# A change to a kernel

A Trainium2 kernel in raw Bass. Each change is traced through the code before it is run; then its result is given, and at the end why.

## The inputs

From the reference program:

~~~python
kernel_name = 'mk_gnn_resnorm_d4_gnn_r8_d339b7'
~~~

The reference program's inputs, by name, type and shape:

~~~text
x: float32 [6250, 128]
src: int32 [106250]
dst: int32 [106250]
edge_type_4: int32 [106250]
edge_weight1: float32 [106250, 1]
node_type_3: int32 [6250]
L0_gnn_W: float32 [128, 128]
L0_gnn_W_self: float32 [128, 128]
L0_gnn_a_in: float32 [4, 64]
L0_gnn_a_out: float32 [4, 64]
L0_gnn_bias: float32 [128]
L0_gnn_ln_gamma: float32 [128]
L0_gnn_ln_beta: float32 [128]
L1_gnn_W_in: float32 [3, 128, 128]
L1_gnn_b_in: float32 [3, 128]
L1_gnn_Wk: float32 [2, 3, 128, 128]
L1_gnn_bk: float32 [2, 3, 128]
L1_gnn_Wq: float32 [2, 3, 128, 128]
L1_gnn_bq: float32 [2, 3, 128]
L1_gnn_Wv: float32 [2, 3, 128, 128]
L1_gnn_bv: float32 [2, 3, 128]
L1_gnn_Wa: float32 [2, 3, 128, 128]
L1_gnn_ba: float32 [2, 3, 128]
L1_gnn_a_rel: float32 [2, 4, 4, 32, 32]
L1_gnn_m_rel: float32 [2, 4, 4, 32, 32]
L1_gnn_mu: float32 [2, 4, 4]
L1_gnn_skip: float32 [2, 3]
L2_gnn_W: float32 [128, 128]
L2_gnn_b: float32 [128]
L3_gnn_edge_w: float32 [1, 128]
L3_gnn_edge_b: float32 [128]
L3_gnn_w1: float32 [128, 128]
L3_gnn_b1: float32 [128]
L3_gnn_w2: float32 [128, 128]
L3_gnn_b2: float32 [128]
L3_gnn_res_w: float32 [128, 128]
L3_gnn_res_b: float32 [128]
L3_gnn_eps: float32 [1]
L3_gnn_gamma: float32 [128]
L3_gnn_beta: float32 [128]
~~~

## The kernel

This version passes the check below. Parts that the changes do not touch are left out, as marked.

~~~python
from contextlib import ExitStack
import concourse.bass as bass
from concourse import mybir
P = 128
N = 6250
E = 106250
D = 128
H = 4
HD = D // H
R = 4
T = 3
NB = -(-N // P)
NP = NB * P
EC = -(-E // (P * 16)) * 16
NT = 880
assert (P * EC + NB * (P - 1)) // P <= NT and P * EC >= E
NTP = 896
TB = NTP // 32
CH = 8
NI = NT // CH // 2
EI = EC // CH // 2
BIG = 1.0e30
RW = 4
# ... lines 24 to 31 left out
ds = bass.ds
# ... lines 33 to 70 left out
def old(c, by=2):
# ... lines 72 to 104 left out
def load_inputs(nc, g, a):
    with Space(nc, "ld") as s:
        loaded, made, chain, cast = s.sem("loaded"), s.sem("made"), s.sem("chain"), s.sem("cast")
        keys = s.sb("keys", [P, 3, EC], I32)
        types = s.sb("types", [P, NB], I32)
        lo = s.sb("lo", [P, EC], I32)
        hi = s.sb("hi", [P, EC], I32)
        full = E // EC
        block = s.block()
        @block.sync
        def _(sp):
# ... lines 116 to 118 left out
            for k, src in enumerate((a.src, a.dst, a.edge_type)):
                sp.dma_start(keys[0:full, k, :], src[0:full * EC].rearrange("(p c) -> p c", c=EC)).then_inc(loaded, 16)
                sp.dma_start(keys[full:full + 1, k, 0:E - full * EC],
                             src[full * EC:E].rearrange("(p c) -> p c", p=1)).then_inc(loaded, 16)
            w = a.edge_weight.rearrange("e o -> (e o)")
            sp.dma_start(g.EW[0:full, :], w[0:full * EC].rearrange("(p c) -> p c", c=EC)).then_inc(loaded, 16)
            sp.dma_start(g.EW[full:full + 1, 0:E - full * EC],
                         w[full * EC:E].rearrange("(p c) -> p c", p=1)).then_inc(loaded, 16)
# ... lines 127 to 240 left out
                      skip_group_check=True).then_inc(counted, 1)
            pe.wait_ge(chain, 1)
            pe.matmul(pt[:, 0:NB], g.ones[:, :], g.CNT[:, k, :], start=True, stop=True).then_inc(summed, 1)
            pe.matmul(pu[:, 0:NB], g.before[:, :], g.CNT[:, k, :], start=True, stop=True).then_inc(summed, 1)
            pe.wait_ge(summed, 3)
            for q in (0, 1):
                pe.matmul(pn[:, q, 0:HT], g.ones[0:NB, :], full[:, q * HT:(q + 1) * HT],
                          start=True, stop=True).then_inc(summed, 1)
def place_edges(nc, g, k, slots, tag):
    with Space(nc, tag) as s:
        staged, hot_lo, hot_hi, turned, copied_b = (s.sem(x) for x in ("staged", "hot_lo", "hot_hi", "turned", "copied_b"))
        copied_f, equal, kept, tally = s.sem("copied_f"), s.sem("equal"), s.sem("kept"), s.sem("tally")
        tallied, carried, seen_ok, found = s.sem("tallied"), s.sem("carried"), s.sem("seen_ok"), s.sem("found")
        picked, ranked, index_ok, small = s.sem("picked"), s.sem("ranked"), s.sem("index_ok"), s.sem("small")
        sent = [s.sem(f"sent{q}") for q in range(4)]
        cleared, reset_ok, zeroed = s.sem("cleared"), s.sem("reset_ok"), s.sem("zeroed")
        dig = s.sb("dig", [P, 2, CH, 2])
        rec = s.sb("rec", [P, 2, CH, RW])
        olo = s.sb("olo", [P, 2, CH, P], BF16)
        ohi = s.sb("ohi", [P, 2, CH, NB], BF16)
        otb = s.sb("otb", [P, 2, CH, P], BF16)
        otf = s.sb("otf", [P, 2, CH, P])
        bm = s.sb("bm", [P, 2, CH, P], BF16)
        before = s.sb("before", [P, CH, P])
        reset = s.sb("reset", [P, NB, CH + 1])
        seq = s.sb("seq", [P, 2, NB, CH + 1])
        seen = s.sb("seen", [P, 2, NB, CH + 1])
        hits = s.sb("hits", [P, 2, CH, NB])
        pos = s.sb("pos", [P, 2, CH])
        posi = s.sb("posi", [P, 2, 3, CH], I32)
        idx = s.sb("idx", [P, 2, CH], U32)
        zrow = s.sb("zrow", [P, NT * RW])
        pt = s.ps("pt", [P, 1, CH, P], BF16)
        pe_q = s.ps("pe_q", [P, CH, P])
        pd = s.ps("pd", [P, 2, 512])
        pr = s.ps("pr", [P, 2, 512])
        waited = s.sem("waited")
        block = s.block()
        @block.sync
        def _(sp):
            sp.wait_ge(zeroed, 1)
            for q in range(4):
                sp.dma_start(slots[q].rearrange("(p c) w -> p (c w)", p=P), zrow[:, :]).then_inc(cleared, 16)
            sp.wait_ge(cleared, 64)
        @block.vector
        def _(v):
            v.memset(zrow[:, :], 0.0).then_inc(zeroed, 1)
            v.memset(reset[:, :, :], 1.0).then_inc(reset_ok, 1)
            v.wait_ge(reset_ok, 1)
            v.memset(reset[:, :, 0:1], 0.0)
            for j in range(CH):
                v.tensor_copy(before[:, j, :], g.before[:, :])
            v.tensor_copy(seen[:, 1, :, CH], g.START[:, k, :]).then_inc(seen_ok, 1)
            def stage(c, i, b):
                move(v, dig[:, b, :, :], g.DIG[:, k, ds(c * CH, CH), :]).then_inc(staged, 1)
            def low_digits(c, i, b):
                v.wait_ge(staged, c + 1)
                if old(c):
                    v.wait_ge(tally, c - 1)
                compare(v, olo[:, b, :, :], g.iota_b[:, :], dig[:, b, :, 0:1]).then_inc(hot_lo, 1)
            def high_digits(c, i, b):
                if old(c):
                    v.wait_ge(found, c - 1)
                compare(v, ohi[:, b, :, :], g.iota_b[:, 0:NB], dig[:, b, :, 1:2]).then_inc(hot_hi, 1)
            def keep_earlier(c, i, b):
                v.wait_ge(equal, c + 1)
                v.tensor_tensor(bm[:, b, :, :], pe_q[:, :, :], before[:, :, :], ALU.mult).then_inc(kept, 1)
            def count_up(c, i, b):
                v.wait_ge(seen_ok, c + 1)
                v.tensor_copy(seq[:, b, :, 0], seen[:, 1 - b, :, CH])
                v.wait_ge(tally, c + 1)
                v.tensor_copy(seq[:, b, :, 1:CH + 1],
                              pd[:, b, 0:CH * NB].rearrange("p (j h) -> p h j", j=CH)).then_inc(carried, 1)
                v.wait_ge(carried, c + 1)
                v.tensor_tensor_scan(seen[:, b, :, :].rearrange("p h j -> p (h j)"),
                                     reset[:, :, :].rearrange("p h j -> p (h j)"),
                                     seq[:, b, :, :].rearrange("p h j -> p (h j)"), 0.0,
                                     ALU.mult, ALU.add).then_inc(seen_ok, 1)
            def finish(c, i, b):
                v.wait_ge(found, c + 1)
# ... lines 321 to 328 stand in the diff
                v.tensor_scalar(rec[:, b, :, 1], g.DIG[:, k, ds(c * CH, CH), 0], 1.0, None, ALU.add)
                v.wait_ge(ranked, c + 1)
                v.tensor_copy(posi[:, b, 0, :], pos[:, b, :]).then_inc(small, 1)
                move(v, rec[:, b, :, 2], g.ET[:, ds(c * CH, CH)])
                v.wait_ge(small, c * 2 + 1)
                v.tensor_scalar(posi[:, b, 1, :], posi[:, b, 0, :], P - 1, None, ALU.bitwise_and)
                v.tensor_scalar(posi[:, b, 2, :], posi[:, b, 0, :], 7, None, ALU.arith_shift_right).then_inc(small, 1)
                move(v, rec[:, b, :, 3], g.EW[:, ds(c * CH, CH)])
                v.wait_ge(small, c * 2 + 2)
                v.scalar_tensor_tensor(out=idx[:, b, :], in0=posi[:, b, 1, :], scalar=float(NT),
                                       in1=posi[:, b, 2, :], op0=ALU.mult, op1=ALU.add).then_inc(index_ok, 1)
            pipeline(v, 2 * EI, (low_digits, 1), (keep_earlier, 0), (finish, -1), (high_digits, 1), (count_up, 0), (stage, 2))
        @block.tensor
        def _(pe):
            def turn(c, i, b):
                pe.wait_ge(hot_lo, c + 1)
                if old(c, 1):
                    pe.wait_ge(copied_f, c)
                    pe.wait_ge(copied_b, c)
                for j in range(CH):
                    last = pe.transpose(pt[:, 0, j, :], olo[:, b, j, :], g.ident_b[:, :])
                last.then_inc(turned, 1)
            def count(c, i, b):
                pe.wait_ge(hot_hi, c + 1)
                if old(c):
                    pe.wait_ge(carried, c - 1)
                for j in range(CH):
                    last = pe.matmul(pd[:, b, j * NB:(j + 1) * NB], olo[:, b, j, :], ohi[:, b, j, :],
                                     start=True, stop=True)
                last.then_inc(tally, 1)
            def equal_digits(c, i, b):
                pe.wait_ge(copied_b, c + 1)
                if old(c, 1):
                    pe.wait_ge(kept, c)
                for j in range(CH):
                    last = pe.matmul(pe_q[:, j, :], otb[:, b, j, :], otb[:, b, j, :], start=True, stop=True)
                last.then_inc(equal, 1)
            def find(c, i, b):
                pe.wait_ge(copied_f, c + 1)
                pe.wait_ge(kept, c + 1)
                pe.wait_ge(seen_ok, c + 2)
                if old(c):
                    pe.wait_ge(picked, c - 1)
                for j in range(CH):
                    pe.matmul(pr[:, b, j * NB:(j + 1) * NB], otf[:, b, j, :], seen[:, b, :, j],
                              start=True, stop=False)
                    last = pe.matmul(pr[:, b, j * NB:(j + 1) * NB], bm[:, b, j, :], ohi[:, b, j, :],
                                     start=False, stop=True)
                last.then_inc(found, 1)
            pipeline(pe, 2 * EI, (turn, 1), (equal_digits, 1), (count, 1), (find, 0))
        @block.scalar
        def _(act):
            def chunk(c, i, b, first):
                act.wait_ge(turned, c + 1)
                if not first:
                    act.wait_ge(found, c - 1)
                act.activation(otb[:, b, :, :], pt[:, 0, :, :], ACT.Copy).then_inc(copied_b, 1)
                act.activation(otf[:, b, :, :], pt[:, 0, :, :], ACT.Copy).then_inc(copied_f, 1)
            pairs(act, EI, chunk)
        @block.gpsimd
        def _(pool):
            pool.wait_ge(cleared, 64)
            passed = Passed(pool, waited)
            def chunk(c, i, b, first):
# ... lines 393 to 406 stand in the diff
        copied = s.sem("copied")
        part = [s.sb(f"part{q}", [P, NTP * RW]) for q in range(4)]
        xl = s.sb("xl", [P, TB * P])
        fl = s.sb("fl", [P, TB, P])
        pt = s.ps("pt", [P, 2, 512])
        block = s.block()
        local4 = part[1]
        lastx = part[2][:, :].rearrange("p (t e) -> p t e", e=P)
        @block.sync
        def _(sp):
            for q in range(4):
                sp.dma_start(part[q][:, 0:NT * RW], slots[q].rearrange("(p c) w -> p (c w)", p=P)).then_inc(loaded, 16)
            sp.wait_ge(chain, 9)
            sp.dma_start(flags, fl[:, :, :].rearrange("p t e -> p (t e)")).then_inc(out, 16)
            sp.wait_ge(loaded, 64)
            sp.wait_ge(out, 16)
        @block.vector
        def _(v):
            link = Chain(v, chain)
            v.wait_ge(loaded, 64)
            w = NT * RW
            v.tensor_tensor(part[0][:, 0:w], part[0][:, 0:w], part[1][:, 0:w], ALU.add)
            link(v.tensor_tensor(part[2][:, 0:w], part[2][:, 0:w], part[3][:, 0:w], ALU.add))
            link(v.tensor_tensor(part[0][:, 0:w], part[0][:, 0:w], part[2][:, 0:w], ALU.add))
            r = part[0][:, 0:w].rearrange("p (t w) -> p t w", w=RW)
            v.tensor_copy(g.OTHER[:, k, 0:NT], r[:, :, 0])
            v.memset(g.LOCAL[:, k, NT:NTP], -1.0)
            link(v.tensor_scalar(g.LOCAL[:, k, 0:NT], r[:, :, 1], -1.0, None, ALU.add))
            if k == 1:
                v.scalar_tensor_tensor(out=g.KVROW[:, 0:NT], in0=r[:, :, 0], scalar=float(R), in1=r[:, :, 2],
                                       op0=ALU.mult, op1=ALU.add)
                link(v.tensor_copy(g.WEIGHT[:, 0:NT], r[:, :, 3]))
            else:
                link(v.memset(fl[:, :, 0:1], 0.0))
            link(v.tensor_copy(local4[:, :].rearrange("p (t h) -> p t h", h=H),
                               cols3(g.LOCAL[:, k, :]).to_broadcast([P, NTP, H])))
            v.wait_ge(copied, TB // 4)
            x3 = xl[:, :].rearrange("p (t e) -> p t e", e=P)
            v.tensor_tensor(fl[:, :, 1:P], x3[:, :, 1:P], x3[:, :, 0:P - 1], ALU.not_equal)
            v.memset(lastx[:, :, P - 1:P], 1.0)
            link(v.memset(fl[:, :, 0:1], 1.0))
            link(v.tensor_copy(lastx[:, :, 0:P - 1], fl[:, :, 1:P]))
            link(v.scalar_tensor_tensor(out=part[2][:, :], in0=xl[:, :], scalar=1.0, in1=part[2][:, :],
                                        op0=ALU.add, op1=ALU.mult))
            v.tensor_scalar(part[2][:, :], part[2][:, :], -1.0, None, ALU.add).then_inc(back, 1)
            v.wait_ge(back, 1)
            link(v.tensor_scalar(fl[:, :, :], fl[:, :, :], -BIG, None, ALU.mult))
            assert link.n == 9
            for m in range(TB // 4):
                v.wait_ge(back, 2 + m)
                o = pt[:, m % 2, :].rearrange("p (t h) -> p t h", h=H)
                v.tensor_copy(g.LAST[:, k, m * P:(m + 1) * P], o[:, :, 0]).then_inc(copied, 1)
        @block.scalar
        def _(act):
            for m in range(TB // 4):
                act.wait_ge(turned, m + 1)
                act.activation(xl[:, m * 512:(m + 1) * 512], pt[:, m % 2, :], ACT.Copy).then_inc(copied, 1)
        @block.tensor
        def _(pe):
            pe.wait_ge(chain, 5)
            for m in range(TB // 4):
                if m >= 2:
                    pe.wait_ge(copied, m - 1)
                for q in range(4):
                    last = pe.transpose(pt[:, m % 2, q * P:(q + 1) * P], local4[:, (4 * m + q) * P:(4 * m + q + 1) * P],
                                        g.ident[:, :])
                last.then_inc(turned, 1)
            pe.wait_ge(back, 1)
            for m in range(TB // 4):
                pe.wait_ge(copied, TB // 4 if m < 2 else TB // 4 + m - 1)
                for q in range(4):
                    last = pe.transpose(pt[:, m % 2, q * P:(q + 1) * P], part[2][:, (4 * m + q) * P:(4 * m + q + 1) * P],
                                        g.ident[:, :])
                last.then_inc(back, 1)
def edge_logits(nc, g, k, table, width, rowidx, node, nw, score, voff, stash, tag):
    with Space(nc, tag) as s:
        index_ok, gathered = s.sem("index_ok"), [s.sem(f"gathered{b}") for b in (0, 1)]
        stored = [s.sem(f"stored{b}") for b in (0, 1)]
        staged, hot, turned, copied, spread = (s.sem(x) for x in ("staged", "hot", "turned", "copied", "spread"))
        raw, kinked, logit = s.sem("raw"), s.sem("kinked"), s.sem("logit")
        G = s.sb("G", [P, 2, CH, width])
        idx = s.sb("idx", [P, 2, CH], U32)
# ... lines 489 to 502 left out
        def _(pool):
            passed = Passed(pool, waited)
            def chunk(c, i, b, first):
# ... lines 506 to 510 left out
                for j in range(CH):
                    pool.indirect_dma_start(
                        out=G[:, b, j, :], out_offset=None, in_=table,
                        in_offset=bass.IndirectOffsetOnAxis(ap=idx[:, b, j:j + 1], axis=0)).then_inc(gathered[b], 16)
# ... lines 515 to 525 left out
        def _(act):
            def index(c, i, b):
                if old(c):
                    act.wait_ge(gathered[b], i * (16 * CH))
                act.activation(idx[:, b, :], rowidx[:, ds(c * CH, CH)], ACT.Copy).then_inc(index_ok, 1)
# ... lines 531 to 802 left out
def plain_sums(nc, g, table, weight, tag):
    w = D + 2 if weight else D
    with Space(nc, tag) as s:
# ... lines 806 to 808 left out
        idx = s.sb("idx", [P, 2, CH], U32)
# ... lines 810 to 816 left out
        def _(pool):
            passed = Passed(pool, waited)
            def chunk(c, i, b, first):
# ... lines 820 to 823 left out
                for j in range(CH):
                    pool.indirect_dma_start(
                        out=G[:, b, j, 0:D], out_offset=None, in_=table,
                        in_offset=bass.IndirectOffsetOnAxis(ap=idx[:, b, j:j + 1], axis=0)).then_inc(gathered[b], 16)
            pairs(pool, NI, chunk)
        @block.scalar
        def _(act):
            def chunk(c, i, b, first):
                if not first:
                    act.wait_ge(gathered[b], i * (16 * CH))
                act.activation(idx[:, b, :], g.OTHER[:, k, ds(c * CH, CH)], ACT.Copy).then_inc(index_ok, 1)
# ... lines 835 to 1190 left out
def attention_mean(v, link, g, eps, rec, dst):
    link(v.tensor_scalar(rec, g.ACC[:, :, D:D + H], eps, None, ALU.add))
    link(v.reciprocal(rec, rec))
    for h in range(H):
        last = v.tensor_tensor(dst[:, :, h * HD:(h + 1) * HD], g.ACC[:, :, h * HD:(h + 1) * HD],
                               rec[:, :, h:h + 1].to_broadcast([P, NB, HD]), ALU.mult)
    link(last)
def add_direction(nc, g, tag):
    with Space(nc, tag) as s:
        rec = s.sb("rec", [P, NB, H])
        sq = s.sb("sq", [P, NB, D])
        def body(v, link, fn):
            attention_mean(v, link, g, 1e-8, rec[:, :, :], sq)
# ... lines 1204 to 1220 left out
def gelu_mean(nc, g, tag):
    c = 0.7978845608028654
    with Space(nc, tag) as s:
        rec = s.sb("rec", [P, NB, H])
        sq = s.sb("sq", [P, NB, D])
        def body(v, link, fn):
            x = g.ACC[:, :, 0:D]
            attention_mean(v, link, g, 1e-16, rec[:, :, :], g.ACC)
# ... lines 1229 to 1501 left out
class Args:
    pass
def gnn_kernel(nc, a, out):
    g = Args()
    with ExitStack() as ctx:
# ... lines 1507 to 1526 left out
        slots = [[dram(f"slots{k}{q}", (P * NT, RW)) for q in range(4)] for k in (0, 1)]
# ... lines 1528 to 1533 left out
        with ExitStack() as sort:
# ... lines 1535 to 1539 left out
            g.NODE = sbs("NODE", [P, 2, EC])
            g.DIG = sbs("DIG", [P, 2, EC, 2])
            g.ET = sbs("ET", [P, EC])
            g.EW = sbs("EW", [P, EC])
            g.BIN = sbs("BIN", [P, 2, NT])
            load_inputs(nc, g, a)
            for k in (0, 1):
                count_keys(nc, g, k, f"cnt{k}")
                place_edges(nc, g, k, slots[k], f"plc{k}")
        for k in (0, 1):
            slot_tables(nc, g, k, slots[k], flags[k], f"tab{k}")
# ... lines 1551 to 1627 left out
~~~

## The check

Each version is built for the chip and then run in the instruction-level simulator with its race detector on. The run must end, and the outputs must be finite and agree with the reference within bounds. A version can fail by a data race, a semaphore race, a deadlock, NaN or inf, wrong values, a read of memory that it has not written, or a refusal by the build. The simulator fills memory that was never written with NaN and refuses most reads of bytes that still belong to an earlier tile.

## Change 1, to the kernel above

~~~diff
--- before.py
+++ after.py
@@ -321,8 +321,7 @@
                 v.tensor_tensor(hits[:, b, :, :], pr[:, b, 0:CH * NB].rearrange("p (j h) -> p j h", j=CH),
                                 ohi[:, b, :, :], ALU.mult).then_inc(picked, 1)
                 if old(c):
-                    for q in range(4):
-                        v.wait_ge(sent[q], (c - 1) * (CH // 4 * 16))
+                    v.wait_ge(sent[b], i * (CH * 16))
                 move(v, rec[:, b, :, 0], g.NODE[:, 1 - k, ds(c * CH, CH)])
                 v.wait_ge(picked, c + 1)
                 v.tensor_reduce(pos[:, b, :], hits[:, b, :, :], AX.X, ALU.add).then_inc(ranked, 1)
@@ -393,14 +392,13 @@
                 pool.wait_ge(index_ok, c + 1)
                 for j in range(CH):
                     q = j % 4
-                    pool.wait_ge(sent[q], (c * 2 + j // 4) * 16)
                     passed()
                     pool.indirect_dma_start(
-                        out=slots[q], out_offset=bass.IndirectOffsetOnAxis(ap=idx[:, b, j:j + 1], axis=0),
-                        in_=rec[:, b, j, :], in_offset=None).then_inc(sent[q], 16)
+                        out=slots[0], out_offset=bass.IndirectOffsetOnAxis(ap=idx[:, b, j:j + 1], axis=0),
+                        in_=rec[:, b, j, :], in_offset=None).then_inc(sent[b], 16)
             pairs(pool, EI, chunk)
-            for q in range(4):
-                pool.wait_ge(sent[q], EC // 4 * 16)
+            for q in range(2):
+                pool.wait_ge(sent[q], EC // 2 * 16)
 def slot_tables(nc, g, k, slots, flags, tag):
     with Space(nc, tag) as s:
         loaded, chain, turned, back, out = s.sem("loaded"), s.sem("chain"), s.sem("turned"), s.sem("back"), s.sem("out")
~~~

### Trace

1. The hunks, in order.
 - `finish` (vector): four waits `sent[q] >= (c - 1) * (CH // 4 * 16)` become one wait `sent[b] >= i * (CH * 16)`. It guards `rec[:, b]` and the later write of `idx[:, b]`.
 - `chunk` (gpsimd): the wait `sent[q] >= (c * 2 + j // 4) * 16` before each scatter is removed; the destination goes from `slots[q]` to `slots[0]`; the increment goes from `sent[q]` to `sent[b]`.
 - Tail: waits on `sent[0]`, `sent[1]` for `EC // 2 * 16` replace four waits for `EC // 4 * 16`.

2. Constants. E/(P*16) = 106250/2048 = 51.88, so EC = 52*16 = 832. EI = 832/8/2 = 52, so there are 104 chunks of 8 columns. Each parity has 52 chunks, hence 52*8*16 = 6656 increments on `sent[b]`. The tail asks 832/2*16 = 6656. The totals agree.

3. Does the vector wait cover buffer reuse? For chunk c = 2i+b, `rec[:, b]` was last read by chunk c-2, the i-th of that parity (counting from 1). By then `sent[b]` can reach at most i*128, since chunk c's scatters wait for `index_ok >= c + 1`, which comes after this wait. At c=2: i=1, wait 128; at c=3 the same on `sent[1]`; at c=103: i=51, wait 6528. The wait equals everything issued so far on that semaphore, so all eight transfers have landed. The old wait, (c-1)*32, counted c-1 chunks at two per queue; the new one is equally complete.

4. Is `sent[b]` a semaphore race, now that eight DMAs are in flight on it? The Trainium skill's DMA page warns that two DMAs in flight sharing a semaphore can satisfy an intermediate threshold from mixed completions. Here every threshold is the full total of all increments issued, so no subset can meet it. The next chunk of the same parity issues only after `index_ok`, which follows the vector wait. The gather code has the same shape: `gathered[b]`, eight transfers per chunk, `act.wait_ge(gathered[b], i * (16 * CH))`. Increments and waits are ordered; the tail wait is also a total.

5. `passed()` remains; its body is left out. It uses `waited`, evidently to order pool's waits with the issue of DMAs. It was constructed with `Passed(pool, waited)` and is still called once per scatter; in the `plain_sums` gather loop the lines show no call between DMAs, but some lines are left out. With an unchanged call count, its own counts are unchanged.

6. What about the destination? Previously each of four tables received scatters serialised by `sent[q]`: the wait for (2c + j//4)*16 is the total of all earlier scatters into that table. Now all go to `slots[0]` with up to sixteen in flight (two chunks), unordered. Do two writes touch the same row? Index: pos = rank position; idx = (pos & 127)*NT + (pos >> 7). Positions come from START plus earlier hits, so real edges get distinct positions, bounded by the assert within P*NT. Padding columns: the sort counts up to P*EC positions including padding, with the assert `P * EC + NB * (P - 1)` covering them all, which suggests distinct positions too, unless padding has digits matching no bin. That is in left-out lines of `load_inputs`. A padding edge with high digit matching nothing would give pos 0, all duplicates at row 0, where a real edge also lands; the passing sum would then already be spoiled by those records, so padding is either distinct or something else unseen.

7. Does the race detector view indirect scatters into one tensor by actual row or by the whole tensor? The original split into four tables and serialised within each, then summed four tables in `slot_tables`; zeroing each beforehand. Four tables with disjoint rows need a sum, an expense in memory and DMAs. That construction has one evident purpose: writes to the same DRAM tensor with data-dependent rows must be ordered. An access with dynamic row indices names the whole of `slots[0]` as possible destination, so two in flight are two unordered writes. With the chunk's j=0 and j=1 scatters into `slots[0]`, nothing on the pool queue waits between them; the skill's DMA page says nothing orders DMAs across the 16 engines, and only the completion semaphore does.

8. Values: if rows are distinct, `slots[0]` holds all records and `slots[1..3]` stay zero from the clear (`cleared` 64 still awaited), so the sum in `slot_tables` is right. Low-order legality is unchanged: same index AP, same source shape, table (P*NT, RW).

9. Deadlock: vector's wait for c=2 needs chunk 0's scatters, which need `index_ok` 1 from `finish(0)`; no cycle.

10. Weighing: counts, totals and values hold. The removed `pool.wait_ge(sent[q], ...)` was the only ordering between consecutive scatters into one table, and now consecutive scatters share `slots[0]` with none. By tensor extent these overlap on the first chunk. Only exact per-row tracking would spare it. The forecast is a data race on `slots[0]` in DRAM.

Verdict before the run: it fails with a data race (chance of passing: 30 in 100).

### Result

The version passed the check.

## Why change 1 passed

A near version failed with a semaphore race:

~~~text
SemaphoreRace: DVE (I-443) waits for semaphore $117 plc0_sent0 >= 32, which can be met by Pool (I-1058) (incremented it to 16), Pool (I-1074) (incremented it to 32) and also by Pool (I-1091) (incremented it to 48), Pool (I-1107) (incremented it to 64): on hardware the wait may pass after either.
~~~

From that version to this one:

~~~diff
--- before.py
+++ after.py
@@ -322,6 +322,5 @@
                                 ohi[:, b, :, :], ALU.mult).then_inc(picked, 1)
                 if old(c):
-                    for q in range(4):
-                        v.wait_ge(sent[q], (c - 1) * (CH // 4 * 16))
+                    v.wait_ge(sent[b], i * (CH * 16))
                 move(v, rec[:, b, :, 0], g.NODE[:, 1 - k, ds(c * CH, CH)])
                 v.wait_ge(picked, c + 1)
@@ -394,12 +393,11 @@
                 for j in range(CH):
                     q = j % 4
-                    pass
                     passed()
                     pool.indirect_dma_start(
                         out=slots[0], out_offset=bass.IndirectOffsetOnAxis(ap=idx[:, b, j:j + 1], axis=0),
-                        in_=rec[:, b, j, :], in_offset=None).then_inc(sent[q], 16)
+                        in_=rec[:, b, j, :], in_offset=None).then_inc(sent[b], 16)
             pairs(pool, EI, chunk)
-            for q in range(4):
-                pool.wait_ge(sent[q], EC // 4 * 16)
+            for q in range(2):
+                pool.wait_ge(sent[q], EC // 2 * 16)
 def slot_tables(nc, g, k, slots, flags, tag):
     with Space(nc, tag) as s:
~~~

The riskiest place is the reuse of `rec[:, b]` while several scatters are in flight with no printed wait on `sent` between them. The line that keeps it right is `v.wait_ge(sent[b], i * (CH * 16))`. Each parity owns a semaphore. Before chunk c = 2i+b, exactly i chunks of that parity have been issued, each adding 8*16 = 128, so the threshold is the full total (128 at c=2). The next increments on `sent[b]` come only after `index_ok`, hence after this wait. The skill's DMA page gives the rule: only a full count means that all data landed, and one semaphore belongs to one in-flight slot.

The near version kept `sent[q]`, shared by both parities, with no pool wait on `sent[q]` between scatters; `index_ok` alone does not show that chunk 0's scatters have landed before chunk 1's are issued. Its wait at c=2 asks for 32, which chunk 0's two scatters reach; but chunk 1's two, the increments to 48 and 64, could already be in flight. The message names exactly those four Pool increments.

Scatters into `slots[0]` drew no report. They are plain writes, and the printed index arithmetic gives distinct positions distinct rows. That positions are distinct rests partly on unprinted code; the agreeing outputs support it. Tables 1 to 3 stay zero, so the sum in `slot_tables` holds.

On a chip. No chip run of this version is shown, and a pass in the simulator leaves that open.

The trace in hindsight. Step 7 went wrong: "An access with dynamic row indices names the whole of `slots[0]` as possible destination". That was assumed about the checker, with a purpose for the four tables guessed from their existence. The run reported no race among these unordered scatters. The printed code pointed the other way: `(pos & 127)*NT + (pos >> 7)` is one-to-one, and step 6 had found real edges at distinct positions. The skill's DMA page demands unique indices within a DMA and a wait before a DMA that reads what an earlier one wrote.

Step 10's "Only exact per-row tracking would spare it" carries the same assumption. Step 2 calls 6656 "increments"; it is the semaphore total, from 416 scatters of 16. Steps 3 and 4 were right and held the decisive count. Step 5's guess about `passed()` stays unproved.

To carry over. When waits between DMAs are removed, check that every increment a semaphore wait does not count is ordered after that wait or after the increments it counts, and that the destination rows differ. Sharing a destination tensor is not in itself a race.
